# A change to a kernel

A Trainium2 kernel in Tile for eight cores. Each change is traced through the code before it is run; then its result is given, and at the end why.

## The inputs

From the reference program:

~~~python
kernel_name = 'mk_audio_tower_d1_tok_aud1d512_400009'
~~~

The reference program's inputs, by name, type and shape, before any split over the cores:

~~~text
x: bfloat16 [32, 160000]
L0_attn_W_Q: bfloat16 [8, 512, 64]
L0_attn_W_K: bfloat16 [8, 512, 64]
L0_attn_W_V: bfloat16 [8, 512, 64]
L0_attn_W_G: bfloat16 [512, 512]
L0_attn_W_O: bfloat16 [512, 512]
L0_attn_gn_weight: bfloat16 [512]
L0_attn_gn_bias: bfloat16 [512]
L0_ffn_W: bfloat16 [256, 512]
L0_ffn_B_param: bfloat16 [256, 512]
L0_ffn_attn_cos: bfloat16 [256, 512]
L0_ffn_attn_sin: bfloat16 [256, 512]
L0_ffn_proj_cos_w: bfloat16 [512, 256]
L0_ffn_proj_sin_w: bfloat16 [512, 256]
~~~

## The kernel

This version passes the check below.

~~~python
import math
from contextlib import ExitStack
import numpy as np
import ml_dtypes
from concourse import mybir
import concourse.bass as bass
BF = mybir.dt.bfloat16
F32 = mybir.dt.float32
I32 = mybir.dt.int32
I16 = mybir.dt.int16
ACT = mybir.ActivationFunctionType
ALU = mybir.AluOpType
AX = mybir.AxisListType.X
NB, S, D, H, DH, NN = 4, 313, 512, 8, 64, 256
P = 105
SP = 315
TP = 106
FC = np.array([0.0, 0.1532, 0.2637, 0.3713, 0.4763, 0.5776, 0.6745, 0.7654, 0.8473, 0.9168, 0.9685, 0.9965])
FS = np.array([0.1111, 0.2217, 0.3315, 0.4394, 0.5444, 0.646, 0.7424, 0.8305, 0.9064, 0.9641, 0.9959])
NE, NO = len(FC), len(FS)
NK = NE + NO
NJ = 16
XMAX = math.sqrt(511.0)
TURN = 65536.0
def input_shard_spec():
    r = ("core_a", "core_b", "hbm")
    return {
        "x": (r, None),
        "L0_ffn_W": (None, r),
        "L0_ffn_B_param": (None, r),
        "L0_ffn_attn_cos": (None, r),
        "L0_ffn_attn_sin": (None, r),
    }
def _interp():
    xs = XMAX * np.cos(np.linspace(0, np.pi / 2, 700))
    w = np.sin(np.linspace(0, np.pi / 2, 500))
    pts, mats = [], []
    for f, nodes, off in ((np.cos, FC, 0.0), (np.sin, FS, 0.5)):
        target = f(np.outer(xs, w))
        lw = np.linalg.lstsq(f(np.outer(xs, nodes)), target, rcond=None)[0]
        xj = (np.arange(NJ) + off) / (NJ - 0.5) * XMAX * 1.5
        b = f(np.outer(xj, w))
        c = np.linalg.solve(b @ b.T + (7e-5) ** 2 * len(w) * np.eye(NJ), b @ lw.T)
        pts.append(xj)
        mats.append(c)
    return pts, mats
def _consts():
    k = np.arange(D)[:, None].astype(np.float64)
    t = np.arange(D)[None, :].astype(np.float64)
    dct = np.cos(np.pi * (2.0 * t + 1.0) * k / (2.0 * D)) * np.sqrt(2.0 / D)
    dct[0] = np.sqrt(1.0 / D)
    sv = (np.arange(0, DH, 2) + 0.4 * DH) / (1.4 * DH)
    pos = np.arange(SP).astype(np.float64)
    scale = sv[None, :] ** (pos / 512.0)[:, None]
    inv = 1.0 / 10000.0 ** (np.arange(DH // 2) / (DH // 2))
    ang = pos[:, None] * inv[None, :]
    tabs = []
    for sc in (scale, 1.0 / scale):
        for fn in (np.cos, np.sin):
            tabs.append(np.tile((fn(ang) * sc).T, (4, 1)))
    xpos = np.stack(tabs, axis=1)
    gam = 1.0 - np.exp(np.linspace(math.log(1.0 / 32), math.log(1.0 / 512), H))
    dist = np.abs(np.arange(5 * P)[None, :] - 2 * P - np.arange(P)[:, None])
    dm = gam[None, :, None] ** dist[:, None]
    pts, mats = _interp()
    cm = np.zeros((32, NK))
    cm[:NJ, :NE] = mats[0]
    cm[NJ:, NE:] = mats[1]
    sc = np.concatenate(pts) / (2 * np.pi)
    ph = np.concatenate([np.full(NJ, 0.25), np.zeros(NJ)])
    fconst = np.concatenate([np.tile(cm, (4, 1)), np.tile(sc, 4)[:, None], np.tile(ph, 4)[:, None], 6.283185 * np.tile(ph, 4)[:, None], np.eye(128)], axis=1)
    bf = lambda a: np.ascontiguousarray(a).astype(ml_dtypes.bfloat16)
    return dict(
        dct=bf(dct.T),
        xpos=bf(xpos),
        dm=bf(dm),
        ident=bf(np.eye(128)),
        fconst=np.ascontiguousarray(fconst).astype(np.float32),
    )
def kernel(tc, ins, outs):
    nc = tc.nc
    V, A, G, T = nc.vector, nc.scalar, nc.gpsimd, nc.tensor
    out = outs[0]
    groups = [list(range(8))]
    cst = {k: nc.inline_tensor(v, name=k) for k, v in _consts().items()}
    MF = NK * 2 * 128
    wall = nc.dram_tensor("wall", [2, 8, 64, MF], BF)
    wdr = nc.dram_tensor("wdr", [128, 128], F32)
    gath = [[nc.dram_tensor("gath%d_%d" % (b, t), [P, 8, D], BF) for t in range(3)] for b in range(NB - 1)]
    left, right = ExitStack(), ExitStack()
    def pool(name, bufs, side="left"):
        return (left if side == "left" else right).enter_context(tc.sbuf_pool(name=name, bufs=bufs, side=side, reuse_waits="tile"))
    with left:
        keep, k2, small = pool("keep", 1), pool("k2", 2), pool("small", 4)
        wa, a2, a1, b2, b1 = pool("wa", 1, "right"), pool("a2", 2, "right"), pool("a1", 1, "right"), pool("b2", 2, "right"), pool("b1", 1, "right")
        psc = left.enter_context(tc.psum_pool(name="psc", bufs=2, reuse_waits="tile"))
        pg = left.enter_context(tc.psum_pool(name="pg", bufs=2, reuse_waits="tile"))
        pacc = left.enter_context(tc.psum_pool(name="pacc", bufs=4, reuse_waits="tile"))
        prep_stack = ExitStack()
        prep = prep_stack.enter_context(tc.sbuf_pool(name="prep", bufs=4))
        prep1 = prep_stack.enter_context(tc.sbuf_pool(name="prep1", bufs=1))
        early = [True]
        turn = {"g": 0, "sc": 0}
        def bank(shape, dt, name, kind="g"):
            own = pg if kind == "g" else psc
            turn[kind] += 1
            if early[0] and turn[kind] % 4 >= 2:
                return pacc.tile(shape, dt, name=name + "_e", tag="acc")
            return own.tile(shape, dt, name=name, tag=kind)
        def load_x(b):
            xn_ = a2.tile([P, 3, D], BF, name="xnat")
            G.memset(xn_[:, 2], 0.0)
            nc.sync.dma_start(out=xn_[:, 0:2], in_=ins["x"][b, 0:2 * P * D].rearrange("(t p d) -> p t d", p=P, d=D))
            nc.sync.dma_start(out=xn_[0:102, 2], in_=ins["x"][b, 2 * P * D:312 * D].rearrange("(p d) -> p d", d=D))
            nc.sync.dma_start(out=xn_[102:103, 2, 0:256], in_=ins["x"][b:b + 1, 312 * D:160000])
            return xn_
        def load_heads(nm):
            raw = prep.tile([128, H, 4, DH], BF, name="wraw", tag="wr", bufs=3)
            nc.sync.dma_start(out=raw[:].rearrange("p h a e -> p h (a e)"), in_=ins[nm][:, :, :].rearrange("h (p a) e -> p h (a e)", a=4))
            return raw
        nat = prep1.tile([128, 4, 2, 64], BF, name="nat")
        nats = ("L0_ffn_W", "L0_ffn_B_param", "L0_ffn_attn_cos", "L0_ffn_attn_sin")
        for i in range(4):
            nc.sync.dma_start(out=nat[:, i], in_=ins[nats[i]][:, :].rearrange("(j n) d -> n j d", j=2))
        ident = keep.tile([128, 128], BF, name="ident")
        nc.scalar.dma_start(out=ident[:], in_=cst["ident"][:, :])
        x0 = load_x(0)
        dct = wa.tile([128, 4, D], BF, name="dct")
        nc.scalar.dma_start(out=dct[:], in_=cst["dct"][:, :].rearrange("(p a) k -> p a k", a=4))
        fconst = keep.tile([128, NK + 3 + 128], F32, name="fconst")
        nc.scalar.dma_start(out=fconst[:], in_=cst["fconst"][:, :])
        identf = fconst[:, NK + 3:]
        qraw = load_heads("L0_attn_W_Q")
        kraw = load_heads("L0_attn_W_K")
        xpos = wa.tile([128, 4, SP], BF, name="xpos")
        nc.sync.dma_start(out=xpos[:], in_=cst["xpos"][:, :, :])
        wg = wa.tile([128, 4, D], BF, name="wg")
        dm = wa.tile([P, H, 5 * P], BF, name="dm")
        wo = wa.tile([128, 4, D], BF, name="wo")
        gnb = keep.tile([128, 2, 4], BF, name="gnb")
        pnat = prep1.tile([128, 2, 4, NN], BF, name="pnat")
        vraw_ = []
        def late_loads():
            vraw_.append(load_heads("L0_attn_W_V"))
            nc.sync.dma_start(out=wg[:], in_=ins["L0_attn_W_G"][:, :].rearrange("(p a) k -> p a k", a=4))
            nc.sync.dma_start(out=dm[:], in_=cst["dm"][:, :, :])
            nc.sync.dma_start(out=wo[:], in_=ins["L0_attn_W_O"][:, :].rearrange("(a p) k -> p a k", p=128))
            nc.sync.dma_start(out=gnb[:, 0], in_=ins["L0_attn_gn_weight"][:].rearrange("(a p) -> p a", p=128))
            nc.sync.dma_start(out=gnb[:, 1], in_=ins["L0_attn_gn_bias"][:].rearrange("(a p) -> p a", p=128))
            nc.sync.dma_start(out=pnat[:, 0], in_=ins["L0_ffn_proj_cos_w"][:, :].rearrange("(a p) n -> p a n", p=128))
            nc.sync.dma_start(out=pnat[:, 1], in_=ins["L0_ffn_proj_sin_w"][:, :].rearrange("(a p) n -> p a n", p=128))
        wv = wa.tile([128, 4, H, DH], BF, name="wv")
        wq = wa.tile([128, 4, 2, 2, 4, 32], BF, name="wq")
        wk = wa.tile([128, 4, 2, 2, 4, 32], BF, name="wk")
        gn = keep.tile([128, 2, 4], F32, name="gn")
        pbufs = [wa.tile([P, 3, SP], BF, name="pb%d" % i) for i in range(4)]
        projT = keep.tile([128, 4, D], BF, name="projT")
        bias = keep.tile([128, 4], F32, name="bias")
        ones = keep.tile([128, 1], BF, name="ones")
        s = keep.tile([128, 4, SP], BF, name="s")
        def prepare_weights():
            for raw, dst in ((qraw, wq), (kraw, wk)):
                for a in range(4):
                    for e in range(2):
                        G.tensor_copy(dst[:, a, e], raw[:, :, a].rearrange("p (g h) (i e) -> p g h i e", g=2, e=2)[:, :, :, :, e])
            for pb in pbufs:
                G.memset(pb[:, :, S:SP], 0.0)
            V.memset(ones[:], 1.0)
            V.memset(s[:, :, S:SP], 0.0)
        def prepare_wv():
            vraw = vraw_[0]
            vr = vraw[:].rearrange("p h a e -> p (h a) e")
            vm = small.tile([128, 32], F32, name="vm")
            V.reduce_sum(vm[:], vr, axis=AX)
            V.tensor_scalar(vm[:], vm[:], 1.0 / DH, None, ALU.mult)
            for a in range(4):
                G.tensor_tensor(wv[:, a], vraw[:, :, a], vm[:].rearrange("p (h a) -> p a h", a=4)[:, a].unsqueeze(2).to_broadcast([128, H, DH]), ALU.subtract)
        ph_e, ph_s = [], []
        dep = mybir.DependencyInfo(mybir.DependencyClass.NoSync, mybir.DependencyReason.DATA)
        def after(inst, others):
            for o in others:
                tc.add_manual_dep(inst.ins, o.ins.name, dep, reason="activation table phase")
            return inst
        def new_phase():
            ph_e.append([])
            ph_s.append([])
        def in_e(inst):
            if len(ph_s) > 1:
                after(inst, ph_s[-2])
            ph_e[-1].append(inst)
        def in_s(inst):
            after(inst, ph_e[-1])
            ph_s[-1].append(inst)
        def rstd_of(var, shape):
            n = shape[1]
            ve = small.tile(shape, F32, name="ve%d" % n)
            V.tensor_scalar(ve[:], var, 1e-5, None, ALU.add)
            r = small.tile(shape, F32, name="rs%d" % n)
            V.tensor_scalar(r[:].bitcast(I32), ve[:].bitcast(I32), -0.5, 1597463007.0, ALU.mult, ALU.add)
            q = small.tile(shape, F32, name="rq%d" % n)
            for _ in range(3):
                V.tensor_tensor(q[:], r[:], r[:], ALU.mult)
                V.scalar_tensor_tensor(q[:], q[:], -0.5, ve[:], ALU.mult, ALU.mult)
                V.scalar_tensor_tensor(r[:], q[:], 1.5, r[:], ALU.add, ALU.mult)
            return r
        def transposed(dst, src):
            for j in range(2):
                ps = bank([128, 2, 3, TP], BF, name="tp")
                for a in range(2):
                    for t in range(3):
                        T.transpose(ps[:, a, t, 0:P], src[:, t].rearrange("s (p a) -> s a p", a=4)[:, 2 * j + a], ident[:P, :P])
                A.activation(dst[:, 2 * j:2 * j + 2].rearrange("p a (t q) -> p a t q", t=3), ps[:, :, :, 0:P], ACT.Copy)
                yield 0.35, 1.2 * j, 1.0
        def layernorm_stats(src, tag):
            mv = small.tile([P, 3, 2], F32, name="mv" + tag)
            for t in range(3):
                st = small.tile([P, 6], F32, name="st" + tag)
                V.bn_stats(st[:], src[:, t])
                V.bn_aggr(mv[:, t], st[:])
            r = rstd_of(mv[:, :, 1], [P, 3])
            return mv, r
        def front(b, xn_, res):
            xT = a1.tile([128, 4, SP], BF, name="xT")
            yield from transposed(xT, xn_)
            h = b2.tile([P, 3, D], F32, name="h")
            for t in range(3):
                ps = bank([128, D], F32, name="mm")
                for a in range(4):
                    T.matmul(ps[:P], lhsT=xT[:, a, t * P:(t + 1) * P], rhs=dct[:, a], start=a == 0, stop=a == 3)
                A.activation(h[:, t], ps[:P], ACT.Copy)
                if t < 2:
                    yield 1.05, 0.0, 0.9
            mv, r = layernorm_stats(h, "1")
            xln = a1.tile([P, 3, D], BF, name="xln")
            for t in range(3):
                V.tensor_scalar(xln[:, t], h[:, t], mv[:, t, 0:1], r[:, t:t + 1], ALU.subtract, ALU.mult)
            yield 1.05, 8.0, 0.9
            yield None
            xnT = a1.tile([128, 4, SP], BF, name="xnT")
            yield from transposed(xnT, xln)
            qk = []
            for wi, w in enumerate((wq, wk)):
                raw = a1.tile([128, 2, 2, SP], BF, name="qkraw")
                for e in range(2):
                    for g in range(2):
                        ps = bank([128, D], F32, name="mm")
                        for a in range(4):
                            T.matmul(ps[:, :SP], lhsT=w[:, a, e, g].rearrange("p h i -> p (h i)"), rhs=xnT[:, a], start=a == 0, stop=a == 3)
                        A.activation(raw[:, e, g], ps[:, :SP], ACT.Copy)
                        yield 0.65, 0.0, 0.7
                pc = a1.tile([128, 2, 2, SP], BF, name="pc")
                pq = a1.tile([128, 2, 2, SP], BF, name="pq")
                flat = lambda ap: ap.rearrange("p e g s -> p (e g) s")
                V.tensor_tensor(flat(pc[:]), flat(raw[:]), xpos[:, 2 * wi].unsqueeze(1).to_broadcast([128, 4, SP]), ALU.mult)
                V.tensor_tensor(flat(pq[:]), flat(raw[:]), xpos[:, 2 * wi + 1].unsqueeze(1).to_broadcast([128, 4, SP]), ALU.mult)
                dst = a2.tile([128, 2, 2, SP], BF, name="qk%d" % wi)
                E = G if wi else V
                E.tensor_tensor(dst[:, 0], pc[:, 0], pq[:, 1], ALU.subtract)
                E.tensor_tensor(dst[:, 1], pc[:, 1], pq[:, 0], ALU.add)
                qk.append(dst)
            yield None
            v = b2.tile([P, 3, H, DH], BF, name="v")
            for t in range(3):
                ps = bank([128, D], F32, name="mm")
                for a in range(4):
                    T.matmul(ps[:P], lhsT=xnT[:, a, t * P:(t + 1) * P], rhs=wv[:, a].rearrange("p h e -> p (h e)"), start=a == 0, stop=a == 3)
                A.activation(v[:, t].rearrange("p h e -> p (h e)"), ps[:P], ACT.Copy)
                yield 1.05, 0.0, 0.9
            res += [h, qk[0], qk[1], v, xnT]
        def swish(xnT, sw):
            for m in range(4):
                ps = bank([128, D], F32, name="mm")
                for a in range(4):
                    T.matmul(ps[:, :SP], lhsT=wg[:, a, m * 128:(m + 1) * 128], rhs=xnT[:, a], start=a == 0, stop=a == 3)
                th = b1.tile([128, SP], F32, name="th")
                in_e(A.activation(th[:], ps[:, :SP], ACT.Tanh, scale=0.5))
                V.scalar_tensor_tensor(sw[:, m], th[:], 1.0, ps[:, :SP], ALU.add, ALU.mult)
                yield 0.65, 0.0, 1.0
        def scores(pr, q, k, sm):
            g, hh0 = pr // 2, 2 * (pr % 2)
            nm = small.tile([P, 2, 3], F32, name="nm")
            for t in range(3):
                pss = [bank([128, D], F32, name="sc", kind="sc") for _ in range(2)]
                for e in range(2):
                    for j in range(2):
                        r0 = 32 * (hh0 + j)
                        T.matmul(pss[j][:P, :S], lhsT=q[r0:r0 + 32, e, g, t * P:(t + 1) * P], rhs=k[r0:r0 + 32, e, g, 0:S], start=e == 0, stop=e == 1)
                for j in range(2):
                    hd = 2 * pr + j
                    V.reduce_max(nm[:, j, t:t + 1], pss[j][:P, :S], axis=AX, negate=True)
                    in_e(A.activation(pbufs[hd % 4][:, t, 0:S], pss[j][:P, :S], ACT.Exp, bias=nm[:, j, t:t + 1], accum_out=sm[:, t, hd:hd + 1]))
                yield 0.8, -1.0, 0.0
        def pv(pr, v, yu):
            ptds = []
            for hd in (2 * pr, 2 * pr + 1):
                pb = pbufs[hd % 4]
                pt = bank([P, 3, 3, TP], BF, name="pt")
                for tt in range(3):
                    for t in range(3):
                        T.transpose(pt[:, 2 - tt, t, 0:P], pb[:, t, tt * P:(tt + 1) * P], ident[:P, :P])
                ptd = a2.tile([P, 3, SP], BF, name="ptd")
                d0 = dm[:, hd, 0:P]
                win = bass.AP(d0.tensor, d0.offset, [d0.ap[0], [P, 3], [P, 3], [1, P]])
                V.tensor_tensor(ptd[:].rearrange("p a (t q) -> p a t q", t=3), pt[:, :, :, 0:P], win, ALU.mult)
                ptds.append(ptd)
                yield 0.5, 1.3 * (hd % 2), 1.5
            yp = bank([128, 3, 2, DH], F32, name="yp")
            for j, hd in enumerate((2 * pr, 2 * pr + 1)):
                for t in range(3):
                    for tt in range(3):
                        T.matmul(yp[:P, t, j], lhsT=ptds[j][:, 2 - tt, t * P:(t + 1) * P], rhs=v[:, tt, hd], start=tt == 0, stop=tt == 2)
            V.tensor_copy(yu[:, :, 2 * pr:2 * pr + 2], yp[:P])
            yield 1.0, 0.0, 0.9
        def tail(h, yu, sm, sw, x2T, h2a):
            yuf = yu[:].rearrange("p t h e -> p (t h) e")
            smf = sm[:].rearrange("p t h -> p (t h)")
            ri = small.tile([P, 24], F32, name="ri")
            V.reciprocal(ri[:], smf)
            sq = b1.tile([P, 24, DH], BF, name="sq")
            V.tensor_tensor(sq[:], yuf, yuf, ALU.mult)
            va = small.tile([P, 24], F32, name="va")
            V.reduce_sum(va[:], sq[:], axis=AX)
            V.tensor_tensor(va[:], va[:], ri[:], ALU.mult)
            V.scalar_tensor_tensor(va[:], va[:], 1.0 / DH, ri[:], ALU.mult, ALU.mult)
            rg = rstd_of(va[:], [P, 24])
            V.tensor_tensor(rg[:], rg[:], ri[:], ALU.mult)
            yn = b1.tile([P, 3, D], BF, name="yn")
            G.tensor_tensor(yn[:].rearrange("p t (h e) -> p (t h) e", h=H), yuf, rg[:].unsqueeze(2).to_broadcast([P, 24, DH]), ALU.mult)
            yield 0.0, 11.0, 0.0
            zT = b1.tile([128, 4, SP], BF, name="zT")
            for j in range(2):
                ps = bank([128, 2, 3, TP], BF, name="tp")
                for a in range(2):
                    for t in range(3):
                        T.transpose(ps[:, a, t, 0:P], yn[:, t, (2 * j + a) * 128:(2 * j + a + 1) * 128], ident[:P, :P])
                    m = 2 * j + a
                    A.activation(zT[:, m].rearrange("p (t q) -> p t q", t=3), ps[:, a, :, 0:P], ACT.Identity, scale=gn[:, 0, m:m + 1], bias=gn[:, 1, m:m + 1])
                yield 0.35, 0.0, 1.6
            V.tensor_tensor(zT[:], zT[:], sw[:], ALU.mult)
            yield 0.0, 2.5, 0.0
            for t in range(3):
                ps = bank([128, D], F32, name="mm")
                for a in range(4):
                    T.matmul(ps[:P], lhsT=zT[:, a, t * P:(t + 1) * P], rhs=wo[:, a], start=a == 0, stop=a == 3)
                V.tensor_tensor(h[:, t], ps[:P], h[:, t], ALU.add)
                yield 1.05, 0.0, 1.0
            mv, r = layernorm_stats(h, "2")
            A.activation(h2a[:], h[:], ACT.Copy)
            for t in range(3):
                V.tensor_scalar(h[:, t], h[:, t], mv[:, t, 0:1], r[:, t:t + 1], ALU.subtract, ALU.mult)
            yield 0.0, 7.5, 0.0
            for a in range(4):
                ps = bank([128, D], F32, name="mm")
                for t in range(3):
                    T.transpose(ps[:, t * P:(t + 1) * P], h[:, t, a * 128:(a + 1) * 128], identf[:P, :P])
                A.activation(x2T[:, a], ps[:, :SP], ACT.Copy)
                yield 0.7, 0.0, 0.8
        def tables():
            mine = prep1.tile([128, NK, 2, 128], BF, name="mine")
            nt = nat[:].rearrange("p i j d -> p i (j d)")
            w0 = prep1.tile([128, 128], F32, name="w0")
            V.scalar_tensor_tensor(w0[:], nt[:, 0], -1.0, nt[:, 0], ALU.mult, ALU.max)
            V.tensor_scalar(w0[:], w0[:], 1.0, None, ALU.add)
            V.reciprocal(w0[:], w0[:])
            nc.sync.dma_start(out=wdr[:, :], in_=w0[:])
            trig = prep1.tile([128, 2, 128], F32, name="trig")
            for i, ph in enumerate((0.25, 0.0)):
                y = prep1.tile([128, 128], F32, name="by%d" % i)
                V.tensor_scalar(y[:], nt[:, 1], 1.0 / (2 * math.pi), ph, ALU.mult, ALU.add)
                yi = prep1.tile([128, 128], I32, name="byi%d" % i)
                V.tensor_copy(yi[:], y[:])
                V.tensor_tensor(y[:], y[:], yi[:], ALU.subtract)
                in_s(A.activation(trig[:, i], y[:], ACT.Sin, scale=6.283185))
            oms = []
            for c in range(4):
                om = prep.tile([128, 8, 128], F32, name="om")
                omf = om[:].rearrange("p c d -> p (c d)")
                src = wdr[:, :].rearrange("(g c n) d -> c g (n d)", g=4, c=4)[c]
                for g in range(4):
                    nc.sync.dma_start(out=omf[32 * g:32 * g + 32], in_=src[g:g + 1].to_broadcast([32, 1024]))
                oi = prep1.tile([128, 1024], I32, name="oi")
                V.tensor_scalar(oi[:], omf, fconst[:, NK:NK + 1], fconst[:, NK + 1:NK + 2], ALU.mult, ALU.add)
                V.scalar_tensor_tensor(omf, omf, fconst[:, NK:NK + 1], oi[:], ALU.mult, ALU.subtract)
                in_s(A.activation(omf, omf, ACT.Sin, scale=6.283185, bias=fconst[:, NK + 2:NK + 3]))
                oms.append(om)
            yield
            ab = prep1.tile([128, 4, 128], F32, name="ab")
            V.tensor_tensor(ab[:, 0], nt[:, 2], trig[:, 0], ALU.mult)
            V.tensor_tensor(ab[:, 1], nt[:, 3], trig[:, 1], ALU.mult)
            V.scalar_tensor_tensor(ab[:, 2], nt[:, 2], -1.0, trig[:, 1], ALU.mult, ALU.mult)
            V.tensor_tensor(ab[:, 3], nt[:, 3], trig[:, 0], ALU.mult)
            abT = prep1.tile([128, 4, 128], F32, name="abT")
            ps = bank([128, 4, 128], F32, name="ps_ab")
            for q in range(4):
                T.transpose(ps[:, q], ab[:, q], identf)
            V.tensor_copy(abT[:], ps[:])
            for c in range(4):
                om = oms[c]
                for g in range(4):
                    ps = bank([128, 8, NK], F32, name="ps_l")
                    for n in range(8):
                        T.matmul(ps[:, n], lhsT=om[32 * g:32 * g + 32, n], rhs=fconst[32 * g:32 * g + 32, 0:NK], start=True, stop=True)
                    n0 = 32 * g + 8 * c
                    for (k0, k1, q) in ((0, NE, 0), (NE, NK, 2)):
                        kn = k1 - k0
                        V.tensor_tensor(
                            mine[:, k0:k1, :, n0:n0 + 8],
                            ps[:, :, k0:k1].rearrange("p n k -> p k n").unsqueeze(2).to_broadcast([128, kn, 2, 8]),
                            abT[:, q:q + 2, n0:n0 + 8].unsqueeze(1).to_broadcast([128, kn, 2, 8]),
                            ALU.mult)
                if c == 1:
                    yield
            with tc.collective(replica_groups=groups, shared_outs=[wall[:, :, :, :]], sems=1) as cc:
                (recv,) = cc.sems
                inc = cc.remote_dma_broadcast_einops(wall[:, :, :, :], mine[:].rearrange("p k o n -> p (k o n)"), remote_sem=recv, repeat="R (j d) f -> S j R d f", sizes={"j": 2})
                cc.wait_inc(recv, inc, acquire=[wall[:, :, :, :]])
            V.tensor_scalar(gn[:], gnb[:], 0.5, None, ALU.mult)
            for o in range(2):
                for hf in range(2):
                    ps = bank([128, 4, 128], BF, name="ps_pr")
                    for a in range(4):
                        T.transpose(ps[:, a], pnat[:, o, a, hf * 128:(hf + 1) * 128], ident[:])
                    V.tensor_copy(projT[:, o * 2 + hf].rearrange("p (a d) -> p a d", a=4), ps[:])
        def wtile(k, src_pool):
            t = src_pool.tile([128, 2, 4, 256], BF, name="wk%d" % k if src_pool is not wf_[0] else "wk")
            nc.sync.dma_start(out=t[:].rearrange("p j g f -> p (j g) f"), in_=wall[:, :, :, k * 256:(k + 1) * 256].rearrange("j r d f -> (j r d) f").rearrange("(x p) f -> p x f", p=128))
            return t
        wf_ = []
        class Ffn:
            def __init__(self, b, x2T, h2a, tiles, wres, gdst):
                self.b, self.x2T, self.h2a, self.tiles, self.wres, self.gdst = b, x2T, h2a, tiles, wres, gdst
                self.q0 = tiles[0] * P
                q1 = min((tiles[-1] + 1) * P, SP)
                self.n, self.nr = q1 - self.q0, min(q1, S) - self.q0
                self.kf, self.units, self.ready, self.acc = 1, 0, {}, None
                self.f, self.w = {}, {}
            def outstanding(self):
                return self.kf - 1 - self.units // 4
            def feat(self, now):
                k, n, q0 = self.kf, self.n, self.q0
                wf, ff, ev = wf_
                fr, ph = (FC[k], 0.25) if k < NE else (FS[k - NE], 0.0)
                u = ff.tile([128, 4, n], I32, name="u", tag="u", bufs=2)
                V.tensor_scalar(u[:], self.x2T[:, :, q0:q0 + n], float(fr / (2 * math.pi) * TURN), ph * TURN, ALU.mult, ALU.add)
                f = ff.tile([128, 4, n], BF, name="f", tag="f")
                in_s(A.activation(f[:].rearrange("p g s -> p (g s)"), u[:].rearrange("p g s -> p (g s)").bitcast(I16)[:, ::2], ACT.Sin, scale=6.283185 / TURN))
                self.f[k], self.ready[k] = f, now
                self.kf += 1
            def unit(self):
                k, g = self.units // 4 + 1, self.units % 4
                if self.acc is None:
                    if self.b == 0:
                        t0 = wtile(0, wf_[0])
                        bps = bank([128, 4, 4], F32, name="bps")
                        for m in range(4):
                            for gg in range(4):
                                T.matmul(bps[:, m, 0:1], lhsT=t0[:, m % 2, gg, 128 * (m // 2):128 * (m // 2) + 128], rhs=ones[:], start=gg == 0, stop=gg == 3)
                        V.tensor_copy(bias[:], bps[:, :, 0])
                    self.acc = [pacc.tile([128, D], F32, name="acc", tag="acc") for m in range(4)]
                if g == 0:
                    self.wt = self.wres[k] if self.wres else wtile(k, wf_[0])
                for m in range(4):
                    T.matmul(self.acc[m][:, :self.nr], lhsT=self.wt[:, m % 2, g, 128 * (m // 2):128 * (m // 2) + 128], rhs=self.f[k][:, g, :self.nr], start=(k == 1 and g == 0), stop=(k == NK - 1 and g == 3))
                self.units += 1
            def finish(self):
                wf, ff, ev = wf_
                b, acc, q0, nr, tiles, gdst, h2a = self.b, self.acc, self.q0, self.nr, self.tiles, self.gdst, self.h2a
                for m in range(4):
                    if m % 2:
                        A.activation(s[:, m, q0:q0 + nr], acc[m][:, :nr], ACT.Identity, bias=bias[:, m:m + 1])
                    else:
                        V.tensor_scalar(s[:, m, q0:q0 + nr], acc[m][:, :nr], bias[:, m:m + 1], None, ALU.add)
                with tc.collective(replica_groups=groups, shared_outs=[gdst[t][:, :, :] for t in tiles], sems=len(tiles)) as cc:
                    for i, t in enumerate(tiles):
                        ps = bank([128, D], F32, name="po")
                        for m in range(4):
                            T.matmul(ps[:P], lhsT=s[:, m, t * P:(t + 1) * P], rhs=projT[:, m], start=m == 0, stop=m == 3)
                        si = ev.tile([P, D], F32, name="si", bufs=2)
                        in_s(A.activation(si[:], ps[:P], ACT.Silu))
                        ot = ev.tile([P, D], BF, name="ot%d" % t)
                        V.tensor_tensor(ot[:], si[:], h2a[:, t], ALU.add)
                        inc = cc.remote_dma_broadcast_einops(gdst[t][:, :, :], ot[:], remote_sem=cc.sems[i], repeat="R p f -> S p R f")
                        cc.wait_inc(cc.sems[i], inc, acquire=[gdst[t][:, :, :]])
                for t in tiles:
                    rows = P if t < 2 else S - 2 * P
                    nc.sync.dma_start(out=out.rearrange("(r c) s d -> c s r d", c=NB)[b, t * P:t * P + rows], in_=gdst[t][:rows])
        ffq = []
        clock = {"pe": 0.0, "act": 0.0}
        banks = [0.0] * 2
        KT = (NK - 1) * 4
        def drain(it, stop=False):
            for y in it:
                if y is None and stop:
                    return
        def chunk(it):
            for y in it:
                if y is None:
                    return
                yield y
        def chain(*its):
            for it in its:
                yield from it
        def fill(keep_k):
            if not ffq:
                return False
            F = ffq[0]
            if F.units + 4 * keep_k >= KT or F.units // 4 + 1 >= F.kf or F.ready[F.units // 4 + 1] > clock["pe"]:
                return False
            F.unit()
            clock["pe"] += 0.65 * F.nr / S
            if F.units == KT:
                F.finish()
                ffq.pop(0)
                clock["pe"] += 4.0
            return True
        def feats(depth):
            if ffq:
                F = ffq[0]
                while F.kf < NK and F.outstanding() < depth:
                    clock["act"] = max(clock["act"], clock["pe"] + 0.9) + 1.2
                    F.feat(clock["act"] + 0.3)
        def run(scoring, streams, keep_k):
            live = [[scoring, 0.0, True]] + [[x, 0.0, False] for x in streams]
            clock["act"] = max(clock["act"], clock["pe"]) + 1.3
            open_s = False
            while live:
                if not open_s and not any(x[2] for x in live):
                    open_s = True
                    clock["act"] += 1.3
                if open_s:
                    feats(7)
                best = None
                for x in live:
                    if max(x[1], 0.0 if x[2] else banks[0]) <= clock["pe"]:
                        best = x
                        break
                if best is None:
                    if fill(keep_k):
                        continue
                    best = min(live, key=lambda x: max(x[1], 0.0 if x[2] else banks[0]))
                    clock["pe"] = max(clock["pe"], best[1], 0.0 if best[2] else banks[0])
                try:
                    cost, delay, evac = next(best[0])
                except StopIteration:
                    live.remove(best)
                    continue
                clock["pe"] += cost
                if delay < 0:
                    clock["act"] = max(clock["act"], clock["pe"] + 0.6) + 1.05
                    best[1] = clock["act"] + 0.1
                else:
                    best[1] = clock["pe"] + delay
                if evac:
                    banks.pop(0)
                    banks.append(clock["pe"] + evac)
                    clock["act"] += 0.3
            feats(7)
        new_phase()
        cur, nxt = [], []
        fg = front(0, x0, cur)
        drain(fg, True)
        prepare_weights()
        tg = tables()
        drain(tg, True)
        drain(fg, True)
        late_loads()
        drain(tg)
        prepare_wv()
        drain(fg)
        prev = None
        with tc.manual_schedule(engines={mybir.EngineType.PE}):
            for b in range(NB):
                h, q, k, v, xnT = cur
                nxt = []
                sm = small.tile([P, 3, H], F32, name="sm")
                sw = None
                for pr in range(4):
                    new_phase()
                    if b == 1 and pr == 1:
                        early[0] = False
                    sc = scores(pr, q, k, sm)
                    if pr == 0:
                        st = [chain(pv(3, prev[0], prev[1]), tail(*prev[2]))] if prev else []
                        run(sc, st, 0)
                        if prev:
                            while ffq:
                                feats(7)
                                clock["pe"] += 0.0 if fill(0) else 0.2
                            ffq.append(Ffn(b - 1, prev[2][4], prev[2][5], [0, 1, 2], None, gath[b - 1]))
                        fg = front(b + 1, load_x(b + 1), nxt) if b + 1 < NB else iter(())
                        yu = b1.tile([P, 3, H, DH], BF, name="yu")
                    else:
                        if pr == 1:
                            sw = b1.tile([128, 4, SP], BF, name="sw")
                            sc = chain(swish(xnT, sw), sc)
                        run(sc, [pv(pr - 1, v, yu), chunk(fg)], 7)
                    if b == 0 and pr == 1:
                        prep_stack.close()
                        wf_ += [pool("wf", 4), pool("ff", 8), pool("ev", 1)]
                x2T = k2.tile([128, 4, SP], F32, name="x2T")
                h2a = k2.tile([P, 3, D], BF, name="h2a")
                prev = (v, yu, (h, yu, sm, sw, x2T, h2a))
                cur = nxt
            new_phase()
            run(iter(()), [chain(pv(3, prev[0], prev[1]), tail(*prev[2]))], 0)
            right.close()
            res = pool("res", 1, "right")
            wres = [None] + [wtile(k, res) for k in range(1, NK)]
            every = [res.tile([P, 8, D], BF, name="every%d" % t) for t in range(3)]
            for tiles in ([0, 1], [2]):
                ffq.append(Ffn(NB - 1, x2T, h2a, tiles, wres, every))
            while ffq:
                feats(7)
                clock["pe"] += 0.0 if fill(0) else 0.2
        right.close()
~~~

## The check

Each version is built for the chip and then run in the instruction-level simulator with its race detector on. The run must end, and the outputs must be finite and agree with the reference within bounds. A version can fail by a data race, a semaphore race, a deadlock, NaN or inf, wrong values, a read of memory that it has not written, or a refusal by the build. The simulator fills memory that was never written with NaN and refuses most reads of bytes that still belong to an earlier tile. Tile gives a tile its slot at its first write; tiles of one tag take their slots in the order in which the code first writes them, while other ready work may be reordered; a deadlock over slots is found when the kernel is built. The race detector takes semaphore waits and drains, with what follows from them, as order. Queue order serves between TensorE's matmuls and transposes, except in the row-tile case below; on another engine it does not order a compute instruction's write after an earlier compute instruction's read, whatever the distance. It also counts as data races, when nothing orders them, two engines on one PSUM bank and 32-partition quadrant, reads included; two matmuls from different row tiles of one tiling mode into one bank and quadrant; and two Pool instructions in which different Q7 cores both read or both write the same 16 partitions, the cores being counted from each operand's start partition. A wait on an engine's compute instruction covers its earlier compute instructions. Most reads of SBUF or PSUM bytes last written under another tensor's name are refused, padding included.

## Change 1, to the kernel above

~~~diff
--- before.py
+++ after.py
@@ -171,7 +171,7 @@
             vraw = vraw_[0]
             vr = vraw[:].rearrange("p h a e -> p (h a) e")
             vm = small.tile([128, 32], F32, name="vm")
-            V.reduce_sum(vm[:], vr, axis=AX)
+            after(V.reduce_sum(vm[:], vr, axis=AX), early_ln)
             V.tensor_scalar(vm[:], vm[:], 1.0 / DH, None, ALU.mult)
             for a in range(4):
                 G.tensor_tensor(wv[:, a], vraw[:, :, a], vm[:].rearrange("p (h a) -> p a h", a=4)[:, a].unsqueeze(2).to_broadcast([128, H, DH]), ALU.subtract)
@@ -219,6 +219,7 @@
                 V.bn_aggr(mv[:, t], st[:])
             r = rstd_of(mv[:, :, 1], [P, 3])
             return mv, r
+        early_ln = []
         def front(b, xn_, res):
             xT = a1.tile([128, 4, SP], BF, name="xT")
             yield from transposed(xT, xn_)
@@ -233,7 +234,9 @@
             mv, r = layernorm_stats(h, "1")
             xln = a1.tile([P, 3, D], BF, name="xln")
             for t in range(3):
-                V.tensor_scalar(xln[:, t], h[:, t], mv[:, t, 0:1], r[:, t:t + 1], ALU.subtract, ALU.mult)
+                xi = V.tensor_scalar(xln[:, t], h[:, t], mv[:, t, 0:1], r[:, t:t + 1], ALU.subtract, ALU.mult)
+            if b == 0:
+                early_ln.append(xi)
             yield 1.05, 8.0, 0.9
             yield None
             xnT = a1.tile([128, 4, SP], BF, name="xnT")
@@ -254,7 +257,7 @@
                 V.tensor_tensor(flat(pc[:]), flat(raw[:]), xpos[:, 2 * wi].unsqueeze(1).to_broadcast([128, 4, SP]), ALU.mult)
                 V.tensor_tensor(flat(pq[:]), flat(raw[:]), xpos[:, 2 * wi + 1].unsqueeze(1).to_broadcast([128, 4, SP]), ALU.mult)
                 dst = a2.tile([128, 2, 2, SP], BF, name="qk%d" % wi)
-                E = G if wi else V
+                E = G if wi and b else V
                 E.tensor_tensor(dst[:, 0], pc[:, 0], pq[:, 1], ALU.subtract)
                 E.tensor_tensor(dst[:, 1], pc[:, 1], pq[:, 0], ALU.add)
                 qk.append(dst)
@@ -272,7 +275,7 @@
                 ps = bank([128, D], F32, name="mm")
                 for a in range(4):
                     T.matmul(ps[:, :SP], lhsT=wg[:, a, m * 128:(m + 1) * 128], rhs=xnT[:, a], start=a == 0, stop=a == 3)
-                th = b1.tile([128, SP], F32, name="th")
+                th = b1.tile([128, SP], F32, name="th", bufs=2)
                 in_e(A.activation(th[:], ps[:, :SP], ACT.Tanh, scale=0.5))
                 V.scalar_tensor_tensor(sw[:, m], th[:], 1.0, ps[:, :SP], ALU.add, ALU.mult)
                 yield 0.65, 0.0, 1.0
@@ -378,12 +381,12 @@
                 src = wdr[:, :].rearrange("(g c n) d -> c g (n d)", g=4, c=4)[c]
                 for g in range(4):
                     nc.sync.dma_start(out=omf[32 * g:32 * g + 32], in_=src[g:g + 1].to_broadcast([32, 1024]))
-                oi = prep1.tile([128, 1024], I32, name="oi")
+                oi = prep1.tile([128, 1024], I32, name="oi", bufs=2)
                 V.tensor_scalar(oi[:], omf, fconst[:, NK:NK + 1], fconst[:, NK + 1:NK + 2], ALU.mult, ALU.add)
-                V.scalar_tensor_tensor(omf, omf, fconst[:, NK:NK + 1], oi[:], ALU.mult, ALU.subtract)
+                last_om = V.scalar_tensor_tensor(omf, omf, fconst[:, NK:NK + 1], oi[:], ALU.mult, ALU.subtract)
                 in_s(A.activation(omf, omf, ACT.Sin, scale=6.283185, bias=fconst[:, NK + 2:NK + 3]))
                 oms.append(om)
-            yield
+            yield None
             ab = prep1.tile([128, 4, 128], F32, name="ab")
             V.tensor_tensor(ab[:, 0], nt[:, 2], trig[:, 0], ALU.mult)
             V.tensor_tensor(ab[:, 1], nt[:, 3], trig[:, 1], ALU.mult)
@@ -393,7 +396,8 @@
             ps = bank([128, 4, 128], F32, name="ps_ab")
             for q in range(4):
                 T.transpose(ps[:, q], ab[:, q], identf)
-            V.tensor_copy(abT[:], ps[:])
+            after(V.tensor_copy(abT[:], ps[:]), [last_om])
+            yield 0.7
             for c in range(4):
                 om = oms[c]
                 for g in range(4):
@@ -408,13 +412,13 @@
                             ps[:, :, k0:k1].rearrange("p n k -> p k n").unsqueeze(2).to_broadcast([128, kn, 2, 8]),
                             abT[:, q:q + 2, n0:n0 + 8].unsqueeze(1).to_broadcast([128, kn, 2, 8]),
                             ALU.mult)
-                if c == 1:
-                    yield
+                    yield 1.8
             with tc.collective(replica_groups=groups, shared_outs=[wall[:, :, :, :]], sems=1) as cc:
                 (recv,) = cc.sems
                 inc = cc.remote_dma_broadcast_einops(wall[:, :, :, :], mine[:].rearrange("p k o n -> p (k o n)"), remote_sem=recv, repeat="R (j d) f -> S j R d f", sizes={"j": 2})
                 cc.wait_inc(recv, inc, acquire=[wall[:, :, :, :]])
             V.tensor_scalar(gn[:], gnb[:], 0.5, None, ALU.mult)
+            yield 0.0
             for o in range(2):
                 for hf in range(2):
                     ps = bank([128, 4, 128], BF, name="ps_pr")
@@ -502,7 +506,9 @@
                 yield from it
         def fill(keep_k):
             if not ffq:
-                return False
+                cost = next(tg, None)
+                clock["pe"] += cost or 0.0
+                return cost is not None
             F = ffq[0]
             if F.units + 4 * keep_k >= KT or F.units // 4 + 1 >= F.kf or F.ready[F.units // 4 + 1] > clock["pe"]:
                 return False
@@ -514,16 +520,27 @@
                 clock["pe"] += 4.0
             return True
         def feats(depth):
-            if ffq:
-                F = ffq[0]
-                while F.kf < NK and F.outstanding() < depth:
+            for F in ffq[:2]:
+                depth -= F.outstanding()
+            for F in ffq[:2]:
+                while F.kf < NK and depth > 0:
+                    depth -= 1
                     clock["act"] = max(clock["act"], clock["pe"] + 0.9) + 1.2
                     F.feat(clock["act"] + 0.3)
-        def run(scoring, streams, keep_k):
-            live = [[scoring, 0.0, True]] + [[x, 0.0, False] for x in streams]
+        def flush(F):
+            while F in ffq:
+                feats(7)
+                clock["pe"] += 0.0 if fill(0) else 0.2
+        carried = []
+        def run(scoring, streams, keep_k, carry=False):
+            live = [[scoring, 0.0, True]] + carried + [[x, 0.0, False] for x in streams]
+            carried.clear()
             clock["act"] = max(clock["act"], clock["pe"]) + 1.3
             open_s = False
             while live:
+                if carry and len(live) == 1 and not live[0][2]:
+                    carried.append(live[0])
+                    break
                 if not open_s and not any(x[2] for x in live):
                     open_s = True
                     clock["act"] += 1.3
@@ -564,10 +581,16 @@
         drain(tg, True)
         drain(fg, True)
         late_loads()
-        drain(tg)
         prepare_wv()
         drain(fg)
         prev = None
+        ffs = []
+        def start_ffn(b, args):
+            ffs.append(Ffn(b, args[4], args[5], [0, 1, 2], None, gath[b]))
+            ffq.append(ffs[-1])
+            early[0] = False
+            return
+            yield
         with tc.manual_schedule(engines={mybir.EngineType.PE}):
             for b in range(NB):
                 h, q, k, v, xnT = cur
@@ -576,25 +599,22 @@
                 sw = None
                 for pr in range(4):
                     new_phase()
-                    if b == 1 and pr == 1:
-                        early[0] = False
                     sc = scores(pr, q, k, sm)
                     if pr == 0:
-                        st = [chain(pv(3, prev[0], prev[1]), tail(*prev[2]))] if prev else []
-                        run(sc, st, 0)
-                        if prev:
-                            while ffq:
-                                feats(7)
-                                clock["pe"] += 0.0 if fill(0) else 0.2
-                            ffq.append(Ffn(b - 1, prev[2][4], prev[2][5], [0, 1, 2], None, gath[b - 1]))
+                        if len(ffs) > 1:
+                            flush(ffs[-2])
+                        run(sc, [chain(pv(3, prev[0], prev[1]), tail(*prev[2]), start_ffn(b - 1, prev[2]))] if prev else [], 0, carry=True)
                         fg = front(b + 1, load_x(b + 1), nxt) if b + 1 < NB else iter(())
-                        yu = b1.tile([P, 3, H, DH], BF, name="yu")
+                        yu = None
                     else:
                         if pr == 1:
-                            sw = b1.tile([128, 4, SP], BF, name="sw")
-                            sc = chain(swish(xnT, sw), sc)
-                        run(sc, [pv(pr - 1, v, yu), chunk(fg)], 7)
+                            yu = b1.tile([P, 3, H, DH], BF, name="yu", bufs=2)
+                            sw = b1.tile([128, 4, SP], BF, name="sw", bufs=2)
+                        swg = [swish(xnT, sw)] if pr == 1 else []
+                        run(chain(*swg, sc), [pv(pr - 1, v, yu), chunk(fg)], 0)
                     if b == 0 and pr == 1:
+                        while fill(0):
+                            pass
                         prep_stack.close()
                         wf_ += [pool("wf", 4), pool("ff", 8), pool("ev", 1)]
                 x2T = k2.tile([128, 4, SP], F32, name="x2T")
@@ -602,6 +622,7 @@
                 prev = (v, yu, (h, yu, sm, sw, x2T, h2a))
                 cur = nxt
             new_phase()
+            flush(ffs[-2])
             run(iter(()), [chain(pv(3, prev[0], prev[1]), tail(*prev[2]))], 0)
             right.close()
             res = pool("res", 1, "right")
~~~

### Trace

1. The hunks in order.
- `prepare_wv`: `reduce_sum` of `vm` gets a NoSync edge from `early_ln`.
- `front`: `early_ln` records the last `xln` write at `b == 0`.
- The rotary combine for `wk` moves from Pool to Vector at `b == 0`.
- `th` gets 2 slots, and so does `oi`.
- `tables`: explicit costs are yielded, and `abT` gets an edge from `last_om`.
- `fill`: pulls `tg` while `ffq` is empty.
- `feats`: shares its depth over two Ffn objects. `flush` is new.
- `run`: `carry` hands an unfinished stream to the next call.
- `drain(tg)` goes. `start_ffn` is new, and `early[0] = False` moves into it.
- Main loop: `yu` and `sw` get 2 slots, and the previous batch's tail may run into `pr == 1`.
- `flush(ffs[-2])` before the last tail.

2. Edges. `early_ln` is filled by the first `drain(fg, True)`, before `prepare_wv` runs. Both ends are Vector instructions and the target is traced later. `last_om` is likewise bound and earlier than the `abT` copy. No cycle arises from these edges.

3. Does `tables` finish before `prep_stack.close()`? After the bare `yield None` it yields 0.7, then 1.8 sixteen times, then 0.0, and none of these is None. `ffq` is empty throughout b=0, so `while fill(0): pass` runs it to its end. `wall`, `gn` and `projT` are all written before the pools close.

4. Space while `prep` is open, in bytes per partition, padded to 32.
- `keep` 7648, `k2` 16256, `small` 3840.
- `wa` 43200, `a2` 20096, `a1` 15712, `b2` 18432.
- `b1` 22432 (with `th`, `yu` and `sw` doubled).
- `prep` 28672, and `prep1` 32768 with two `oi`.
- The total is 209056. The Trainium skill's SBUF page leaves about 208 KiB, so about 3,800 remain. The later `wf`, `ff`, `ev` sum, 53888, is below the 61440 of the prep pools.

5. The Vector combine at b=0 reads `pc` and `pq` and writes `dst`, all bf16 in SBUF from partition 0. It is legal.

6. What does the carry let overlap? `run(..., carry=True)` stops at `if carry and len(live) == 1 and not live[0][2]`. Walk b=1, pr=0 from PE clock 0.
- Scores t0 ends at 0.8. The two `pt` steps end at 1.3 and 1.8.
- Scores t1 runs from 2.55 to 3.35, and `yp` ends at 4.35.
- The first tail step yields `0.0, 11.0, 0.0`, so the tail is next due at 15.35.
- Scores t2 ends at 5.9, and scoring is removed near 7.65.

The tail of b=0 is carried with nearly all its work undone. Before the change, `run` finished the tail here.

7. Which tiles now live together? `h` is `b2.tile(...)`, `bufs=2`. In b=1, pr=1 the tail of batch 0 still adds into `h0`, normalises it and transposes it with `T.transpose(ps[:, t * P:(t + 1) * P], h[:, t, ...], identf...)`. `h1` is current. `chunk(fg)` writes `h2`. That is three tiles in two slots. `yu` and `sw` got a second slot, `h` no third. `A.activation(h[:, t], ps[:P], ACT.Copy)` for `h2` therefore needs `h0` released, which follows its last transpose.

8. Does the emission order put `h2` before those transposes? Continue with pr=1 from 7.65.
- Four swish steps end at 10.25, scores t0 at 11.05.
- `pt` steps end at 11.55 and 12.05, scores t1 at 13.6, `yp` at 14.6.
- The first `xT` transposes end at 14.95, scores t2 at 16.15.
- The tail's two `zT` steps end at 16.5 and 16.85. At 18.1 its multiply yields a delay of 2.5, so it is due at 20.6.
- The second `xT` step ends at 18.45 and is due again at 19.65, before 20.6.
- Hence the first `h2` matmul group is emitted at 19.65. The three `wo` groups follow, ending at 23.85.
- The tail then yields `0.0, 7.5, 0.0`, due at 31.35. In that gap `h2` t=1 and t=2 are emitted, by about 26.

All three `h2` groups precede the transposes that release `h0`. The block is `manual_schedule(engines={PE})`, so PE keeps this order.

9. Can PE still reach the transposes? Each unevacuated `h2` group holds its PSUM slot. Count `turn["g"]`.
- `front(0)` takes 5+10+3 = 18.
- `tables` takes 1+16+4 = 21, reaching 39.
- b=0: pr=1 takes 4+3+5, pr=2 takes 3+10, pr=3 takes 3+3, reaching 70.
- b=1: `pv(3)` reaches 73, swish 77, `pv(0)` 80, two `xT` and two `zT` steps 84.

So `h2` t=0 is turn 85. The `wo` groups are 86 to 88, `h2` t=1 is 89 and t=2 is 90. With `early[0]` still true, turns 85 and 89 leave 1 modulo 4, so both lie in `pg`, which has `bufs=2`. Turn 90 goes to `pacc`. The tail's transposes of `h0` start at 91 (`pacc`) and 92 (`pg`). Turn 92 finds both `pg` slots held by `h2` results whose copies wait for `h0`, and `h0` waits for transposes at and after turn 92 on PE. That is a cycle.

10. Does this hang on the exact modelled clock? At b=1 a different interleaving could put the held turns in `pacc` and pass. At b=2, however, `start_ffn` has set `early[0] = False`, so every "g" bank is one of two `pg` slots, while `h3` needs `h1` back from the carried tail. Two of the three `h3` groups ahead of the `h1` transposes suffice, and the 7.5 gap invites them. The ACT clock, pushed by `feats`, shifts that case, so it is likely rather than counted.

11. Could reordering help? ACT may take other ready work, but the `h2` copies are unready for want of a slot, and PE order is fixed. Tiles of one tag take slots in code order. No other line frees `h0`.

12. Other places: `flush(ffs[-2])` at b=3 and at the end ends the older Ffn before its x2T and h2a slots return. `ffs` then holds two and three entries, so the index is valid. `u`, `f` and `acc` are still taken in queue order.

13. Weighing: space fits narrowly, and the tables and new edges close. The carried tail against the two `h` slots forms a wait cycle through the two `pg` banks, counted at b=1 and likely again at b=2. The forecast is a deadlock over slots, met when the kernel is built; the residual doubt lies in the hand-run clock.

Verdict before the run: it deadlocks (chance of passing: 14 in 100).

### Result

The version deadlocked.

~~~text
concourse.bass_interp.DeadlockException: Deadlock detected!
Tile wk_1796 (needed by I-1797, InstDMACopy from kernel.py::430) is waiting for a slot of tag 'wk' (without tag= or offset=, a tile's tag is its name) of pool 'wf' (bufs=4); all of that tag's slots are held by wk_1550, wk_1574, wk_1629, wk_1721.
Tile h_1420 (needed by I-1426, InstActivation from kernel.py::231) is waiting for a slot of tag 'h' (without tag= or offset=, a tile's tag is its name) of pool 'b2' (bufs=2); all of that tag's slots are held by h_189, h_672.
Tile mm_1472 (needed by I-1473, InstMatmult from kernel.py::358) is waiting for a slot of tag 'g' of pool 'pg' (bufs=2); all of that tag's slots are held by mm_1421, mm_1427.
If the tiles on a line above must be live at the same time, raise bufs= for their tag or give some of them another tag.
Core 0, ins I-1441, InstBNStats from kernel.py::218 deadlocked waiting for instruction I-1426, InstActivation from kernel.py::231 to complete in instruction I-1441
Core 0, ins I-1442, InstBNStatsAggregate from kernel.py::219 deadlocked waiting for instruction I-1441, InstBNStats from kernel.py::218 to complete in instruction I-1442
Core 0, ins I-1444, InstBNStats from kernel.py::218 deadlocked waiting for instruction I-1432, InstActivation from kernel.py::231 to complete in instruction I-1444
Core 0, ins I-1444, InstBNStats from kernel.py::218 deadlocked waiting for instruction I-1441, InstBNStats from kernel.py::218 to start in instruction I-1444
Core 0, ins I-1445, InstBNStatsAggregate from kernel.py::219 deadlocked waiting for instruction I-1444, InstBNStats from kernel.py::218 to complete in instruction I-1445
Core 0, ins I-1447, InstBNStats from kernel.py::218 deadlocked waiting for instruction I-1444, InstBNStats from kernel.py::218 to start in instruction I-1447
Core 0, ins I-1450, InstTensorScalarPtr from kernel.py::197 deadlocked waiting for instruction I-1448, InstBNStatsAggregate from kernel.py::219 to complete in instruction I-1450
[cut]
~~~

## Trying a fix

Steps 7 to 9 found it: `h_1420` is `h2`, `h_189` and `h_672` are `h0` and `h1`, and `mm_1421` and `mm_1427` keep both `pg` slots from `mm_1472`, a line-358 transpose of `h0`. The carried tail must be emitted before `h2`; a third `h` slot needs 6144 bytes, above step 4's about 3,800.

~~~diff
--- before.py
+++ after.py
@@ -612,5 +612,9 @@
                             sw = b1.tile([128, 4, SP], BF, name="sw", bufs=2)
                         swg = [swish(xnT, sw)] if pr == 1 else []
-                        run(chain(*swg, sc), [pv(pr - 1, v, yu), chunk(fg)], 0)
+                        ahead = chunk(fg)
+                        if carried:
+                            carried[0][0] = chain(carried[0][0], ahead)
+                            ahead = iter(())
+                        run(chain(*swg, sc), [pv(pr - 1, v, yu), ahead], 0)
                     if b == 0 and pr == 1:
                         while fill(0):
~~~

The next front now starts only once the carried tail is exhausted, so every read of the old `h` is traced before the request for its slot, at each batch. Scores, swish and `pv` still overlap the tail, and no space is added. `start_ffn` runs before the front, so `acc` takes `pacc` after the last early bank there. A second fault hidden behind the first, in the interleaved Ffn work or the tables, remains the doubt; no other tile found needs a slot that is released later in the trace. Chance of passing: 80 in 100.

The patched version passed the check.

The pass confirms that the emission order was the fault. The patch cures it, though it was not run on a chip. It gives up the overlap of the carried tail with the first chunk of the next front, and holds back the `xT` transposes, which need no `h` slot. "must be emitted before `h2`" is too wide: `oi` back at one slot returns 4096 bytes, and about 3,800 + 4096 exceeds 6144, so a third `h` slot would fit.

## Why change 1 failed

The deciding rule, that a tile takes its slot at its first write and shares `bufs` slots with its tag, comes from the check's text and the message; `manual_schedule` keeps PE in emission order. In the passing kernel `run(sc, st, 0)` drained the tail before `load_x(b + 1)`, so two `h` were enough.

On a chip. The build stops while the instructions are being ordered, so no program exists and nothing reaches a chip.

The trace in hindsight. The forecast was right, and by the true cause.

False details:
- Step 8, "The three `wo` groups follow": ids 1421 to 1472 have room only for the three `h2` groups, their layernorm and the tail's first `identf` group. So the `wo` groups came before `h2` t=0, and all three `h2` groups, not only t=1 and t=2, were emitted in the 7.5 gap. The walk "from PE clock 0" (step 6) guessed idle ACT and bank clocks.
- Step 9, "`h2` t=0 is turn 85": by its own count of 84, the `wo` groups are 85 to 87 and `h2` takes 88, 89 and 90. Both 88 and 89 fall in `pg`, and the block at turn 92 stands.

The result settles step 10's doubt whether b=1 suffices. Its b=2 case was not reached in the failing version, and the patched version, which emits each carried tail before the next front, cannot show it. The space sum in step 4 recounts correctly.

To carry over. When a change lets one stage's tail run on into the next stage's work, count for each tile the tail still reads how many of that tag are then live against its `bufs`. Check too which PSUM slots stay held while a fixed PE order waits for the release.
